# A change to a kernel

A Trainium2 kernel in raw Bass for eight cores. Each change is traced through the code before it is run; then its result is given, and at the end why.

## The inputs

From the reference program:

~~~python
kernel_name = 'mk_seq_preln_d2_jaxref_1024_8afe0c'
~~~

The reference program's inputs, by name, type and shape, before any split over the cores:

~~~text
L0_attn_x: float32 [8, 2048, 1024]
L0_attn_W_DQ: float32 [512, 64]
L0_attn_W_UQ: float32 [64, 512]
L0_attn_W_DKV: float32 [1024, 64]
L0_attn_W_UKV: float32 [128, 1024]
L0_attn_W_QR: float32 [64, 64]
L0_attn_W_KR: float32 [64, 64]
L0_attn_W_O: float32 [64, 64]
L0_attn_q_norm_w: float32 [64]
L0_attn_k_norm_w: float32 [64]
L0_ffn_weight: float32 [1024, 1024]
L1_attn_W_dq: float32 [256, 1024]
L1_attn_W_uq: float32 [1024, 256]
L1_attn_W_dkv: float32 [256, 1024]
L1_attn_W_uk: float32 [1024, 256]
L1_attn_W_uv: float32 [1024, 256]
L1_attn_W_o: float32 [1024, 1024]
L1_ffn_W1: float32 [1024, 4096]
L1_ffn_b1: float32 [4096]
L1_ffn_quantum_phases: float32 [4096]
L1_ffn_quantum_weights_real: float32 [4096]
L1_ffn_quantum_weights_imag: float32 [4096]
L1_ffn_W2: float32 [4096, 1024]
L1_ffn_b2: float32 [1024]
~~~

## The kernel

This version passes the check below. Parts that the changes do not touch are left out, as marked.

~~~python
import math
import numpy as np
import concourse.bass as bass
import concourse.mybir as mybir
from concourse.bass_utils import run_bass_kernel_spmd
F32 = mybir.dt.float32
BF16 = mybir.dt.bfloat16
AF = mybir.ActivationFunctionType
OP = mybir.AluOpType
AX = mybir.AxisListType
T = 2048
D = 1024
NCH = 8
NQ = 4
QW = 512
NKC = 16
HD = 64
RMS_EPS = 1.1920929e-07
LN_EPS = 1e-5
DFF = 4096
# ... lines 21 to 26 stand in the diff
SBANK = (0, 1, 4, 5)
PBANK = (2, 3, 7)
class Sig:
    def __init__(self, nc, name, counted, known):
        self.sem = nc.semaphore(name).__enter__()
# ... lines 32 to 37 stand in the diff
        self.n += 16
        self.counted[(self.name, *step)] = self.n
        return self.sem, 16
    def at(self, *step):
        return self.sem, self.known[(self.name, *step)] if self.known else 1
def blocks():
    return [(h, qq, kc) for h in range(16) for qq in range(NQ) for kc in range(4 * qq + 4)]
BLK = blocks()
# ... lines 46 to 51 left out
class Kernel:
    def __init__(self, known):
        self.nc = bass.Bass("TRN2", target_bir_lowering=False)
        self.counted = {}
# ... lines 56 to 58 left out
    def sig(self, name):
        return Sig(self.nc, name, self.counted, self.known)
    def declare_dram(self):
        self.dr = {}
        for name, shape, dt in (
# ... lines 64 to 69 left out
                ("wuv1", [D, 256], F32), ("wo1T", [D, D], F32), ("w1p", [DFF, D], F32),
                ("w2", [DFF, D], F32), ("b1", [32, 128], F32), ("th1", [32, 128], F32),
                ("qwr", [32, 128], F32), ("qwi", [32, 128], F32), ("b2", [8, 128], F32),
                ("ident", [128, 128], F32), ("mask", [128, 4 * QW], BF16),
                ("identb", [128, 128], BF16), ("all1", [128, 128], F32),
                ("one1", [1, 128], F32), ("ones2b", [128, 2], F32), ("onesb2", [2, 128], F32)):
            self.dr[name] = self.nc.dram_tensor(name, shape, dt, kind="ExternalInput").ap()
        self.y_out = self.nc.dram_tensor("y_out", [T, D], F32, kind="ExternalOutput").ap()
    def sb(self, name, shape, dt=F32):
        return self.nc.alloc_sbuf_tensor(name, list(shape), dt)
    def ov(self, name, shape, dt, off):
# ... lines 81 to 87 stand in the diff
        self.I128 = self.sb("I128", [128, 128])
        self.ALL1 = self.sb("ALL1", [128, 128])
        self.ONES2B = self.sb("ONES2B", [128, 2])
        self.ONESB2 = self.sb("ONESB2", [2, 128])
        self.ONE1 = self.sb("ONE1", [1, 128])
        self.SM = self.sb("SM", [128, 64])
        self.ROWS = self.sb("ROWS", [2, QW])
        self.SC = [self.sb(f"SC_{i}", [128, QW]) for i in range(4)]
        self.RBF = self.sb("RBF", [128, QW])
        self.TMPE = self.sb("TMPE", [128, QW])
        self.I128B = self.sb("I128B", [128, 128], BF16)
        self.VEC = self.sb("VECL", [128, 192])
        self.TR32 = self.sb("TR32", [32, 128])
        self.base = self.nc.sbuf_top - 104 * K
        self.PS = [self.nc.alloc_psum_tensor(f"PS{i}", [128, QW], F32) for i in range(8)]
# ... lines 103 to 145 left out
        self.CKV = [self.ov(f"CKV{i}", [128, T], F32, i * 8 * K) for i in range(2)]
        self.UU = [self.ov(f"UU{i}", [128, T], F32, 16 * K + i * 8 * K) for i in range(2)]
        self.WA = [self.ov(f"L1W{i}", [128, T], F32, 48 * K + i * 8 * K) for i in range(2)]
        self.WUQT = self.ov("WUQT", [128, T], F32, 94 * K)
        self.QP = self.ov("QP", [128, T], F32, 48 * K)
        self.KHD = self.ov("KHD", [128, T], F32, 56 * K)
        self.VFA1 = self.ov("VFA1", [128, T], F32, 64 * K)
        self.VFB1 = self.ov("VFB1", [128, T], F32, 72 * K)
        self.XNH = self.ov("XNH", [128, 8 * QW], BF16, 0)
# ... lines 155 to 165 stand in the diff
        self.const_ld = self.sig("const_ld")
        self.w0a_ld = self.sig("w0a_ld")
        self.diag_ld = self.sig("diag_ld")
        self.wpa_ld, self.wpb_ld = self.sig("wpa_ld"), self.sig("wpb_ld")
        self.wtr_ld = [self.sig(f"wtr_ld{i}") for i in range(2)]
# ... lines 171 to 179 stand in the diff
        for i in range(16):
            e.dma_start(out=self.TM[i][:], in_=self.dr["x_in"][128 * i:128 * (i + 1), :]).then_inc(*self.x_ld[i].up16("x"))
        e.dma_start(out=self.I128[:, :], in_=self.dr["ident"][:, :]).then_inc(*self.ident_ld.up16("i"))
        for nm, dst in (("mask", self.MSK), ("all1", self.ALL1), ("one1", self.ONE1), ("ones2b", self.ONES2B),
                        ("onesb2", self.ONESB2), ("identb", self.I128B)):
            e.dma_start(out=dst[:, :], in_=self.dr[nm][:, :]).then_inc(*self.const_ld.up16("all"))
    def pe_entry(self, e):
        e.wait_ge(*self.ident_ld.at("i"))
        for c in range(NCH):
            for g in range(4):
# ... lines 190 to 192 left out
                for j in range(4):
                    tt = 4 * g + j
                    if c == 0:
                        e.wait_ge(*self.x_ld[tt].at("x"))
# ... lines 197 to 199 left out
    def dve_entry(self, e):
        for c in range(NCH):
            for g in range(4):
                n = 4 * c + g
                e.wait_ge(*self.pe.at("xT", n))
                e.tensor_copy(self.X[c][:, QW * g:QW * (g + 1)], self.PS[g % 2][:]).then_inc(*self.dve.up("x", n))
    def pe_ln(self, e, ln, qq):
        cols = slice(QW * qq, QW * (qq + 1))
        if qq:
            e.wait_ge(*self.act.at("ln_m2", ln, qq - 1))
        for c in range(NCH):
            e.matmul(self.PS[4][:], self.ALL1[:], self.X[c][:, cols], start=(c == 0), stop=(c == 7)).then_inc(*self.pe.up("ln_s", ln, qq, c))
            e.wait_ge(*self.act.at("ln_sq", ln, qq, c))
            e.matmul(self.PS[5][:], self.ALL1[:], self.SC[c % 2][:], start=(c == 0), stop=(c == 7)).then_inc(*self.pe.up("ln_q", ln, qq, c))
    def act_ln(self, e, ln, qq):
        cols = slice(QW * qq, QW * (qq + 1))
        for c in range(NCH):
# ... lines 217 to 220 left out
            e.activation(self.SC[c % 2][:], self.X[c][:, cols], AF.Square).then_inc(*self.act.up("ln_sq", ln, qq, c))
        e.wait_ge(*self.pe.at("ln_q", ln, qq, 7))
        e.activation(self.MU[:, cols], self.PS[4][:], AF.Identity, scale=1.0 / D).then_inc(*self.act.up("mu", ln, qq))
        if qq:
            e.wait_ge(*self.act.at("rb", ln, qq - 1))
        e.activation(self.SC[2][:], self.PS[5][:], AF.Identity, scale=1.0 / D).then_inc(*self.act.up("ln_m2", ln, qq))
        e.wait_ge(*self.act.at("mu", ln, qq))
        e.activation(self.SC[3][:], self.MU[:, cols], AF.Square).then_inc(*self.act.up("ln_mu2", ln, qq))
# ... lines 229 to 231 left out
        e.activation(self.RBC[:, cols], self.SC[3][:], AF.Exp, scale=-0.5).then_inc(*self.act.up("rb", ln, qq))
    def dve_ln(self, e, ln, qq):
        e.wait_ge(*self.act.at("ln_mu2", ln, qq))
        e.tensor_tensor(self.SC[2][:], self.SC[2][:], self.SC[3][:], OP.subtract).then_inc(*self.dve.up("ln_sub", ln, qq))
        e.wait_ge(*self.dve.at("ln_sub", ln, qq))
        e.tensor_single_scalar(self.SC[2][:], self.SC[2][:], LN_EPS, OP.add).then_inc(*self.dve.up("ln_var", ln, qq))
    def pe_head(self, e, L, h, kt, qt, vt, rows):
        half = h % 2
        hs_ctx, hs_z = (HI, LO) if half else (LO, HI)
        for qq in range(NQ):
# ... lines 242 to 244 left out
            for kc in range(kcmax + 2):
                if kc < kcmax:
# ... lines 247 to 255 left out
                    mm.then_inc(*self.pe.up("S", L, n))
# ... lines 257 to 268 left out
    def pe_ctx(self, e, L, w):
# ... lines 270 to 273 left out
        e.matmul(self.PS[6][hs_ctx, :], self.I128[hs_z, hs_z], self.RBF[hs_z, :], start=True, stop=True).then_inc(*self.pe.up("rzT", L, w))
    def act_head(self, e, L, h, col):
# ... lines 276 to 279 left out
        for qq in range(NQ):
            kcmax = 4 * qq + 4
            w = 4 * h + qq
            for kc in range(kcmax):
# ... lines 284 to 286 left out
                e.wait_ge(*self.pe.at("S", L, n))
                e.activation(self.E32[kc % 3][:], self.PS[SBANK[n % 4]][:], AF.Exp, bias=negc).then_inc(*self.act.up("exp", L, n))
# ... lines 289 to 291 left out
            e.activation(self.TMPE[hs_z, :], self.PS[PBANK[w % 3]][hs_z, :], AF.Ln).then_inc(*self.act.up("lnz", L, w))
            e.wait_ge(*self.act.at("lnz", L, w))
            e.activation(self.RBF[hs_z, :], self.TMPE[hs_z, :], AF.Exp, scale=-1.0).then_inc(*self.act.up("rz", L, w))
# ... lines 295 to 300 left out
    def dve_ctx(self, e, L, w):
        h, qq = w // 4, w % 4
# ... lines 303 to 305 left out
        e.tensor_copy(self.RBF[hs, :], self.PS[6][hs, :]).then_inc(*self.dve.up("rzc", L, w))
        e.wait_ge(*self.dve.at("rzc", L, w))
        e.tensor_tensor(self.TMPE[hs, :], self.PS[PBANK[w % 3]][hs, :], self.RBF[hs, :], OP.mult).then_inc(*self.dve.up("ctx", L, w))
        e.wait_ge(*self.dve.at("ctx", L, w))
        e.tensor_tensor(x, x, self.TMPE[hs, :], OP.add).then_inc(*self.dve.up("xadd", L, w))
    def dve_bound(self, e, L, h, qt, kt, col):
        e.tensor_reduce(self.SC[0][:, 0:1], qt[:, 0:T], AX.X, OP.max, apply_absolute_value=True).then_inc(*self.dve.up("bq", L, h))
        e.tensor_reduce(self.SC[0][:, 1:2], kt[:, 0:T], AX.X, OP.max, apply_absolute_value=True).then_inc(*self.dve.up("bk", L, h))
        e.wait_ge(*self.act.at("bnorm", L, h))
        e.tensor_tensor(self.SC[0][:, 6:7], self.SC[0][:, 4:5], self.SC[0][:, 5:6], OP.mult).then_inc(*self.dve.up("bprod", L, h))
        e.wait_ge(*self.dve.at("bprod", L, h))
        e.tensor_scalar(self.SM[:, col:col + 1], self.SC[0][:, 6:7], 43.0, -1.0, OP.min, OP.mult).then_inc(*self.dve.up("negc", L, h))
# ... lines 318 to 325 left out
    def sp_l0a(self, e):
        for nm, dst, cols in (("wdq", self.W_DQ, 64), ("wuqT", self.W_UQ, 64), ("wdkv", self.W_DKV, 64), ("wukvT", self.W_UKV, 128)):
            for ch in range(self.dr[nm].shape[0] // 128):
                e.dma_start(out=dst[:, cols * ch:cols * (ch + 1)], in_=self.dr[nm][128 * ch:128 * (ch + 1), :]).then_inc(*self.w0a_ld.up16("all"))
        for hs in (LO, HI):
            for nm, dst in (("wqrT", self.W_QR), ("wkrT", self.W_KR), ("woT", self.W_O)):
                e.dma_start(out=dst[hs, :], in_=self.dr[nm][:, :]).then_inc(*self.w0a_ld.up16("all"))
            for nm, col in (("qnw", 0), ("knw", 1)):
                e.dma_start(out=self.SM[hs, col:col + 1], in_=self.dr[nm][0:1, :]).then_inc(*self.w0a_ld.up16("all"))
        e.wait_ge(*self.dve.at("diag"))
        for tn, c0 in ((self.EQT, 0), (self.EKT, 64), (self.WOE2, 128)):
            e.dma_start(out=tn[64:128, 64:128], in_=self.STG[:, c0:c0 + 64]).then_inc(*self.diag_ld.up16("all"))
# ... lines 338 to 360 left out
        for tn, c0 in ((self.EQT, 0), (self.EKT, 64), (self.WOE2, 128)):
# ... lines 362 to 459 left out
    def dve_l0a(self, e, c):
        if c:
            e.wait_ge(*self.pe.at("PV", 0, 80 * c - 1))
        for i in range(11):
# ... lines 464 to 473 left out
                    e.tensor_copy(self.VFB[:, 128 * kc + 64:128 * (kc + 1)], self.PS[2 + kc % 2][:, 64:128]).then_inc(*self.dve.up("V", c, kc))
# ... lines 475 to 480 left out
            if 2 <= i <= 9:
# ... lines 482 to 484 left out
                rb = self.RSBP[k % 2]
# ... lines 486 to 573 left out
        for tt in range(16):
# ... lines 575 to 588 left out
        for qq in range(NQ):
# ... lines 590 to 614 left out
            e.tensor_copy(self.AT[m][:], self.PS[2][0:128, 0:256]).then_inc(*self.dve.up("at", m))
# ... lines 616 to 650 left out
        for tt in range(16):
# ... lines 652 to 675 left out
        for qq in range(NQ):
# ... lines 677 to 709 left out
    def pool_l0f(self, e):
        e.wait_ge(*self.pe.at("vef", 1, 1))
        e.wait_ge(*self.act.at("rb", 1, 3))
        for tt in range(16):
            cols = slice(128 * tt, 128 * (tt + 1))
            for ci in range(4):
# ... lines 716 to 719 left out
                e.wait_ge(*self.pool.at("xs", tt, ci))
                e.tensor_tensor(d, d, self.RBC[:, cols], OP.mult).then_inc(*self.pool.up("xt", 1, tt, ci))
        for qq in range(NQ):
            cols = slice(QW * qq, QW * (qq + 1))
            e.wait_ge(*self.dve.at("rab", qq))
            for cp in range(0, NCH, 2):
# ... lines 726 to 731 left out
                for j in range(2):
                    d = self.XN[:, QW * j:QW * (j + 1)]
                    e.tensor_tensor(d, self.X[cp + j][:, cols], self.MU[:, cols], OP.subtract).then_inc(*self.pool.up("qs", qq, cp, j))
                    e.wait_ge(*self.pool.at("qs", qq, cp, j))
                    e.tensor_tensor(d, d, self.RBC[:, cols], OP.mult).then_inc(*self.pool.up("qn", qq, cp, j))
# ... lines 737 to 741 left out
            for m in range(NCH):
                e.wait_ge(*self.dve.at("ff0", qq, m))
                e.tensor_tensor(self.X[m][:, cols], self.X[m][:, cols], self.SC[2 + m % 2][:], OP.add).then_inc(*self.pool.up("ff0", qq, m))
    def act_l0f(self, e):
        e.wait_ge(*self.dve.at("sm30"))
        for qq in range(NQ):
            for cp in range(0, NCH, 2):
# ... lines 749 to 753 left out
                e.activation(self.U[:], self.XN[:], AF.Identity, bias=self.SM[:, 30:31], scale=1.0).then_inc(*self.act.up("u", qq, cp))
                e.wait_ge(*self.act.at("u", qq, cp))
                e.activation(self.R[:], self.U[:], AF.Copy).then_inc(*self.act.up("r", qq, cp))
    def sp_l1a(self, e):
        e.wait_ge(*self.act.at("rb", 2, 3))
        e.wait_ge(*self.pool.at("ff0", 3, 7))
        for nm, dst in (("wdq1T", self.WA[0]), ("wdkv1T", self.WA[1])):
            for ch in range(8):
                e.dma_start(out=dst[:, 256 * ch:256 * (ch + 1)], in_=self.dr[nm][128 * ch:128 * (ch + 1), :]).then_inc(*self.w1a_ld.up16("down"))
        for ch in range(2):
            e.dma_start(out=self.WUQT[:, 1024 * ch:1024 * (ch + 1)], in_=self.dr["wuq1T"][128 * ch:128 * (ch + 1), :]).then_inc(*self.w1b_ld.up16("up"))
        for k, (nm, nch) in enumerate((("b1", 32), ("b2", 8), ("qwr", 32), ("th1", 32), ("qwi", 32))):
            if k:
                e.wait_ge(*self.pe.at("vecT", k - 1))
            e.dma_start(out=self.TR32[0:nch, :], in_=self.dr[nm][0:nch, :]).then_inc(*self.tr_ld.up16(k))
    def pe_l1a_down(self, e):
        e.wait_ge(*self.w1a_ld.at("down"))
        for qq in range(NQ):
# ... lines 772 to 779 left out
    def dve_l1a_down(self, e):
        for qq in range(NQ):
            cols = slice(QW * qq, QW * (qq + 1))
            for c in range(NCH):
# ... lines 784 to 787 left out
                e.tensor_tensor(self.SC[0][:], self.X[c][:, cols], self.MU[:, cols], OP.subtract).then_inc(*self.dve.up("xs1", qq, c))
                e.wait_ge(*self.dve.at("xs1", qq, c))
                e.tensor_tensor(self.SC[0][:], self.SC[0][:], self.RBC[:, cols], OP.mult).then_inc(*self.dve.up("xn1", qq, c))
# ... lines 791 to 802 left out
    def pe_l1a(self, e, c):
# ... lines 804 to 808 left out
        if c == 2:
            for k, (c0, nch) in enumerate(((64, 32), (96, 8), (104, 32), (0, 32), (32, 32))):
# ... lines 811 to 813 left out
                e.transpose(self.PS[7][0:128, 0:nch], self.TR32[0:nch, :], self.I128[0:nch, 0:nch]).then_inc(*self.pe.up("vecT", k))
        for qq in range(NQ):
# ... lines 816 to 818 left out
        for qq in range(NQ):
# ... lines 820 to 823 left out
        for kc in range(NKC):
# ... lines 825 to 840 left out
        for qq in range(NQ):
            e.wait_ge(*self.pe.at("q1", c, qq))
            e.tensor_copy(self.QP[:, QW * qq:QW * (qq + 1)], self.PS[2 + qq][:]).then_inc(*self.dve.up("q1", c, qq))
        for qq in range(NQ):
            e.wait_ge(*self.pe.at("k1", c, qq))
            e.tensor_copy(self.KHD[:, QW * qq:QW * (qq + 1)], self.PS[2 + qq][:]).then_inc(*self.dve.up("k1", c, qq))
        for kc in range(NKC):
# ... lines 848 to 862 left out
    def dve_l1f_prologue(self, e):
        V, S = self.VEC, self.SC[1]
        for k, (c0, nch) in enumerate(((64, 32), (96, 8), (104, 32), (0, 32), (32, 32))):
            e.wait_ge(*self.pe.at("vecT", k))
            e.tensor_copy(V[:, c0:c0 + nch], self.PS[7][0:128, 0:nch]).then_inc(*self.dve.up("vec", k))
        e.wait_ge(*self.dve.at("vec", 4))
        e.tensor_copy(S[:, 96:128], V[:, 0:32]).then_inc(*self.dve.up("tsin"))
        e.wait_ge(*self.dve.at("tsin"))
        e.tensor_copy(V[:, 136:168], S[:, 96:128]).then_inc(*self.dve.up("ts2"))
# ... lines 872 to 874 left out
        e.tensor_scalar(V[:, 136:168], S[:, 96:128], 1.0, PI_F / 2.0, OP.mult, OP.add).then_inc(*self.dve.up("ts3"))
        e.wait_ge(*self.dve.at("ts3"))
        self.dve_rred(e, 136, "cos")
        e.wait_ge(*self.act.at("cos"))
        e.tensor_tensor(self.SC[2][:, 32:64], self.SC[2][:, 0:32], V[:, 32:64], OP.mult)
        e.tensor_tensor(self.SC[3][:, 32:64], self.SC[3][:, 0:32], V[:, 104:136], OP.mult).then_inc(*self.dve.up("ph_a"))
        e.wait_ge(*self.dve.at("ph_a"))
        e.tensor_tensor(self.SC[2][:, 32:64], self.SC[2][:, 32:64], self.SC[3][:, 32:64], OP.add).then_inc(*self.dve.up("ph_b"))
        e.wait_ge(*self.dve.at("ph_b"))
        e.scalar_tensor_tensor(V[:, 32:64], self.SC[2][:, 32:64], 0.1, V[:, 32:64], OP.mult, OP.mult)
# ... lines 885 to 902 stand in the diff
        e.scalar_tensor_tensor(V[:, c0:c0 + 32], S[:, 64:96], -TPI_LO, V[:, c0:c0 + 32], OP.mult, OP.add).then_inc(*self.dve.up(nm, "lo"))
        e.wait_ge(*self.dve.at(nm, "lo"))
    def act_l1f_prologue(self, e):
        e.wait_ge(*self.dve.at("sin", "lo"))
        e.activation(self.SC[2][:, 0:32], self.VEC[:, 136:168], AF.Sin).then_inc(*self.act.up("sin"))
        e.wait_ge(*self.dve.at("cos", "lo"))
        e.activation(self.SC[3][:, 0:32], self.VEC[:, 136:168], AF.Sin).then_inc(*self.act.up("cos"))
# ... lines 910 to 1113 stand in the diff
        e.wait_ge(*self.dve.at("x", 31))
        for qq in range(NQ):
            self.pe_ln(e, 0, qq)
        self.pe_l0a_weights(e)
        e.wait_ge(*self.act.at("rb", 0, 3))
        for c in range(NCH):
            self.pe_l0a(e, c)
        e.wait_ge(*self.dve.at("xadd", 0, 63))
        for qq in range(NQ):
            self.pe_ln(e, 1, qq)
        e.wait_ge(*self.act.at("rb", 1, 3))
        self.pe_l0f(e)
        e.wait_ge(*self.pool.at("ff0", 3, 7))
        for qq in range(NQ):
            self.pe_ln(e, 2, qq)
        e.wait_ge(*self.act.at("rb", 2, 3))
        self.pe_l1a_down(e)
        for c in range(NCH):
            self.pe_l1a(e, c)
        e.wait_ge(*self.dve.at("xadd", 1, 63))
        for qq in range(NQ):
# ... lines 1135 to 1141 stand in the diff
            self.act_ln(e, 0, qq)
        for c in range(NCH):
            self.act_l0a(e, c)
        e.wait_ge(*self.dve.at("xadd", 0, 63))
        for qq in range(NQ):
            self.act_ln(e, 1, qq)
        self.act_l0f(e)
        e.wait_ge(*self.pool.at("ff0", 3, 7))
        for qq in range(NQ):
            self.act_ln(e, 2, qq)
        for c in range(NCH):
            self.act_l1a(e, c)
        e.wait_ge(*self.dve.at("xadd", 1, 63))
        for qq in range(NQ):
            self.act_ln(e, 3, qq)
        self.act_l1f(e)
    def run_dve(self, e):
        self.dve_entry(e)
        for qq in range(NQ):
            self.dve_ln(e, 0, qq)
        e.wait_ge(*self.act.at("rb", 0, 3))
# ... lines 1163 to 1165 left out
        for qq in range(NQ):
            self.dve_ln(e, 1, qq)
        e.wait_ge(*self.act.at("rb", 1, 3))
        self.dve_l0f(e)
        for qq in range(NQ):
            self.dve_ln(e, 2, qq)
        e.wait_ge(*self.act.at("rb", 2, 3))
        self.dve_l1a_down(e)
        for c in range(NCH):
            self.dve_l1a(e, c)
        for qq in range(NQ):
# ... lines 1177 to 1183 stand in the diff
        self.pool_l0f(e)
        self.pool_l1f(e)
    def run_sp(self, e):
        self.sp_entry(e)
        self.sp_l0a(e)
# ... lines 1189 to 1195 stand in the diff
            block.tensor(self.run_pe)
            block.vector(self.run_dve)
            block.scalar(self.run_act)
            block.gpsimd(self.run_pool)
            block.sync(self.run_sp)
        return self.nc
def build_program():
    first = Kernel({})
    first.build()
    return Kernel(first.counted).build()
# ... lines 1206 to 1265 left out
def kernel(**inputs):
    nc = _get_nc()
    in_maps = [_host_inputs(inputs, c) for c in range(8)]
    res = run_bass_kernel_spmd(nc, in_maps, core_ids=list(range(8)))
    return np.stack([r["y_out"] for r in res.results]).astype(np.float32)
~~~

## The check

Each version is built for the chip and then run in the instruction-level simulator with its race detector on. The run must end, and the outputs must be finite and agree with the reference within bounds. A version can fail by a data race, a semaphore race, a deadlock, NaN or inf, wrong values, a read of memory that it has not written, or a refusal by the build. The simulator fills memory that was never written with NaN and refuses most reads of bytes that still belong to an earlier tile.

## Change 1, to the kernel above

~~~diff
--- before.py
+++ after.py
@@ -21,6 +21,9 @@
 FCW = 128
 NFC = DFF // FCW
 PI_F = float(np.float32(math.pi))
+MAGIC = 12582912.0
+INV2PI = float(np.float32(1.0 / (2.0 * math.pi)))
+SIN_SCALE = 6.2831845
 TPI_HI = float(np.float32(2.0 * math.pi))
 TPI_LO = float(np.float32(2.0 * math.pi - float(np.float32(2.0 * math.pi))))
 LO, HI = slice(0, 64), slice(64, 128)
@@ -32,6 +35,7 @@
         self.name, self.counted, self.known, self.n = name, counted, known, 0
     def up(self, *step):
         self.n += 1
+        assert (self.name, *step) not in self.counted
         self.counted[(self.name, *step)] = self.n
         return self.sem, 1
     def up16(self, *step):
@@ -81,7 +85,8 @@
         return self.nc.alloc_sbuf_tensor_at(name, list(shape), dt, offset=self.base + off)
     def allocate(self):
         K = 1024
-        self.X = [self.sb(f"X{c}", [128, T]) for c in range(NCH)]
+        self.XA = self.sb("XA", [128, NCH, T])
+        self.X = [self.XA[:, c, :] for c in range(NCH)]
         self.MU = self.sb("MU", [128, T])
         self.RBC = self.sb("RBC", [128, T])
         self.E32 = [self.sb(f"E32_{i}", [128, QW]) for i in range(3)]
@@ -155,11 +160,12 @@
         self.XNL = self.ov("XNL", [128, 8 * QW], BF16, 8 * K)
         self.ACH = self.ov("ACH", [128, 32 * QW], BF16, 16 * K)
         self.ACL = self.ov("ACL", [128, 32 * QW], BF16, 48 * K)
-        self.W1F = [self.ov(f"W1F{i}", [128, 1024], F32, 80 * K + i * 4096) for i in range(2)]
-        self.WH = [self.ov(f"W1H{i}", [128, 1024], BF16, 88 * K + i * 4096) for i in range(2)]
-        self.WL = [self.ov(f"W1L{i}", [128, 1024], BF16, 90 * K + i * 4096) for i in range(2)]
-        self.W2F = [self.ov(f"W2F{i}", [128, 1024], F32, 96 * K + i * 4096) for i in range(2)]
-        self.XO = [self.ov(f"XO{i}", [128, 1024], F32, 40 * K + i * 4096) for i in range(2)]
+        self.WF = [self.ov(f"WF{i}", [128, 1024], F32, 80 * K + i * 4096) for i in range(3)]
+        self.WH = [self.ov(f"WH{i}", [128, 1024], BF16, 92 * K + i * 2048) for i in range(3)]
+        self.WL = [self.ov(f"WL{i}", [128, 1024], BF16, 98 * K + i * 2048) for i in range(3)]
+        self.TB = [self.E32[0], self.E32[1], self.E32[2], self.RBF]
+        self.FB = [self.TMPE, self.SC[0]]
+        self.XT = [self.SC[1], self.SC[2]]
     def signals(self):
         self.x_ld = [self.sig(f"x_ld{i}") for i in range(16)]
         self.ident_ld = self.sig("ident_ld")
@@ -171,9 +177,8 @@
         self.rowr_ld = self.sig("rowr_ld")
         self.w1a_ld, self.w1b_ld = self.sig("w1a_ld"), self.sig("w1b_ld")
         self.tr_ld = self.sig("tr_ld")
-        self.w1f_ld = [self.sig(f"w1f_ld{i}") for i in range(2)]
-        self.w2f_ld = [self.sig(f"w2f_ld{i}") for i in range(2)]
-        self.y_st = [self.sig(f"y_st{i}") for i in range(2)]
+        self.wf_ld = [self.sig(f"wf_ld{i}") for i in range(3)]
+        self.y_st = self.sig("y_st")
         self.pe, self.dve = self.sig("pe_step"), self.sig("dve_step")
         self.act, self.pool = self.sig("act_step"), self.sig("pool_step")
     def sp_entry(self, e):
@@ -885,18 +890,12 @@
         e.scalar_tensor_tensor(V[:, 0:32], V[:, 64:96], 0.1, V[:, 0:32], OP.mult, OP.add).then_inc(*self.dve.up("th"))
         e.wait_ge(*self.dve.at("th"))
         self.dve_rred(e, 0, "theta")
+        e.tensor_single_scalar(V[:, 0:32], V[:, 0:32], INV2PI, OP.mult).then_inc(*self.dve.up("turns"))
     def dve_rred(self, e, c0, nm):
         V, S = self.VEC, self.SC[1]
-        e.tensor_scalar(S[:, 0:32], V[:, c0:c0 + 32], 1.0 / (2 * math.pi), 8.5, OP.mult, OP.add).then_inc(*self.dve.up(nm, "t"))
+        e.tensor_single_scalar(S[:, 0:32], V[:, c0:c0 + 32], INV2PI, OP.mult).then_inc(*self.dve.up(nm, "t"))
         e.wait_ge(*self.dve.at(nm, "t"))
-        e.tensor_copy(S[:, 32:64], S[:, 0:32]).then_inc(*self.dve.up(nm, "c"))
-        e.wait_ge(*self.dve.at(nm, "c"))
-        for k in (8.0, 4.0, 2.0, 1.0):
-            e.tensor_scalar(S[:, 64:96], S[:, 32:64], k, k, OP.is_ge, OP.mult).then_inc(*self.dve.up(nm, "b", k))
-            e.wait_ge(*self.dve.at(nm, "b", k))
-            e.tensor_tensor(S[:, 32:64], S[:, 32:64], S[:, 64:96], OP.subtract).then_inc(*self.dve.up(nm, "s", k))
-            e.wait_ge(*self.dve.at(nm, "s", k))
-        e.scalar_tensor_tensor(S[:, 64:96], S[:, 0:32], -8.0, S[:, 32:64], OP.add, OP.subtract).then_inc(*self.dve.up(nm, "n"))
+        e.tensor_scalar(S[:, 64:96], S[:, 0:32], MAGIC, MAGIC, OP.add, OP.subtract).then_inc(*self.dve.up(nm, "n"))
         e.wait_ge(*self.dve.at(nm, "n"))
         e.scalar_tensor_tensor(V[:, c0:c0 + 32], S[:, 64:96], -TPI_HI, V[:, c0:c0 + 32], OP.mult, OP.add).then_inc(*self.dve.up(nm, "hi"))
         e.wait_ge(*self.dve.at(nm, "hi"))
@@ -910,204 +909,236 @@
     def sp_l1f(self, e):
         e.wait_ge(*self.pe.at("v1", 7, 15))
         e.wait_ge(*self.pe.at("PV", 1, 639))
+        for g in range(64 * NQ):
+            qq, stage, i = g // 64, g // 32 % 2, g % 32
+            if g >= 3:
+                e.wait_ge(*self.dve.at("wl", g - 3))
+            src = self.dr["w2" if stage else "w1p"]
+            e.dma_start(out=self.WF[g % 3][:], in_=src[128 * i:128 * (i + 1), :]).then_inc(*self.wf_ld[g % 3].up16(g))
+            if qq and g % 64 in (16, 22, 28, 34):
+                self.sp_y(e, 4 * (qq - 1) + (g % 64 - 16) // 6)
+        for tt in range(12, 16):
+            self.sp_y(e, tt)
+        e.wait_ge(*self.y_st.at(15))
+    def sp_y(self, e, tt):
+        e.wait_ge(*self.act.at("yT", tt))
+        e.wait_ge(*self.dve.at("yT", tt))
+        e.dma_start(out=self.y_out[128 * tt:128 * (tt + 1), :].rearrange("p (c j) -> p c j", c=NCH),
+                    in_=self.XA[:, :, 128 * tt:128 * (tt + 1)]).then_inc(*self.y_st.up16(tt))
+    def act_wh(self, e, g):
+        if g < 64 * NQ:
+            e.wait_ge(*self.wf_ld[g % 3].at(g))
+            if g >= 3:
+                e.wait_ge(*self.pe.at("tile", g - 3))
+            e.activation(self.WH[g % 3][:], self.WF[g % 3][:], AF.Copy).then_inc(*self.act.up("wh", g))
+    def dve_wl(self, e, g):
+        if g < 64 * NQ:
+            e.wait_ge(*self.act.at("wh", g))
+            e.tensor_tensor(self.WL[g % 3][:], self.WF[g % 3][:], self.WH[g % 3][:], OP.subtract).then_inc(*self.dve.up("wl", g))
+    def act_turns(self, e, qq, fc):
+        n = NFC * qq + fc
+        e.wait_ge(*self.pe.at("tile", 64 * qq + fc))
+        if n >= 4:
+            e.wait_ge(*self.pool.at("acl", n - 4))
+        e.activation(self.TB[n % 4][:], self.PS[fc % 4][:], AF.Identity, bias=self.VEC[:, fc:fc + 1],
+                     scale=0.1 * INV2PI).then_inc(*self.act.up("turns", n))
+    def act_sine(self, e, n):
+        e.wait_ge(*self.dve.at("frac", n))
+        e.activation(self.TB[n % 4][:], self.FB[n % 2][:], AF.Sin, scale=SIN_SCALE).then_inc(*self.act.up("sine", n))
+    def act_ach(self, e, n):
+        qq, fc = n // NFC, n % NFC
+        e.wait_ge(*self.dve.at("a", n))
+        if qq and fc == 0:
+            e.wait_ge(*self.pe.at("tile", 64 * qq - 1))
+        e.activation(self.ACH[:, QW * fc:QW * (fc + 1)], self.TB[n % 4][:], AF.Copy).then_inc(*self.act.up("ach", n))
+    def act_xnh(self, e, qq, c):
+        e.wait_ge(*(self.pool.at("xnb", qq, c) if qq or c % 2 else self.dve.at("xnb", qq, c)))
+        if qq:
+            e.wait_ge(*self.pe.at("tile", 64 * qq - 33))
+        e.activation(self.XNH[:, QW * c:QW * (c + 1)], self.XT[c % 2][:], AF.Copy).then_inc(*self.act.up("xnh", qq, c))
+    def act_y(self, e, tt):
+        e.wait_ge(*self.pe.at("yT", tt))
+        e.activation(self.XA[:, 0:4, 128 * tt:128 * (tt + 1)], self.PS[4 + 2 * (tt % 2)][:].rearrange("p (c j) -> p c j", c=4),
+                     AF.Copy).then_inc(*self.act.up("yT", tt))
+    def dve_y(self, e, tt):
+        e.wait_ge(*self.pe.at("yT", tt))
+        e.tensor_copy(self.XA[:, 4:8, 128 * tt:128 * (tt + 1)],
+                      self.PS[5 + 2 * (tt % 2)][:].rearrange("p (c j) -> p c j", c=4)).then_inc(*self.dve.up("yT", tt))
+    def act_l1f(self, e):
+        for g in range(2):
+            self.act_wh(e, g)
+        for c in range(NCH):
+            self.act_xnh(e, 0, c)
+        for g in range(64 * NQ):
+            qq, stage, i = g // 64, g // 32 % 2, g % 32
+            n = NFC * qq + i
+            if stage == 0:
+                if i:
+                    self.act_turns(e, qq, i - 1)
+                self.act_wh(e, g + 2)
+                if i > 1:
+                    self.act_ach(e, n - 2)
+                if i:
+                    self.act_sine(e, n - 1)
+                if qq and i in (12, 18, 24, 30):
+                    self.act_y(e, 4 * (qq - 1) + (i - 12) // 6)
+            else:
+                if i == 0:
+                    self.act_turns(e, qq, 31)
+                self.act_wh(e, g + 2)
+                if i == 0:
+                    self.act_ach(e, n + 30)
+                    self.act_sine(e, n + 31)
+                if i == 1:
+                    self.act_ach(e, n + 30)
+                if qq + 1 < NQ and 3 <= i < 11:
+                    self.act_xnh(e, qq + 1, i - 3)
+        for tt in range(12, 16):
+            self.act_y(e, tt)
+    def dve_frac(self, e, n):
+        e.wait_ge(*self.act.at("turns", n))
+        if n >= 2:
+            e.wait_ge(*self.act.at("sine", n - 2))
+        e.tensor_scalar(self.FB[n % 2][:], self.TB[n % 4][:], MAGIC, MAGIC, OP.add, OP.subtract).then_inc(*self.dve.up("whole", n))
+        e.wait_ge(*self.dve.at("whole", n))
+        e.tensor_tensor(self.FB[n % 2][:], self.TB[n % 4][:], self.FB[n % 2][:], OP.subtract).then_inc(*self.dve.up("frac", n))
+    def dve_a(self, e, n):
+        fc = n % NFC
+        t = self.TB[n % 4]
+        e.wait_ge(*self.act.at("sine", n))
+        e.scalar_tensor_tensor(t[:], t[:], self.VEC[:, 32 + fc:33 + fc], self.PS[fc % 4][:], OP.mult, OP.add).then_inc(*self.dve.up("q", n))
+        e.wait_ge(*self.dve.at("q", n))
+        e.tensor_scalar(t[:], t[:], self.VEC[:, 64 + fc:65 + fc], 0.0, OP.add, OP.max).then_inc(*self.dve.up("a", n))
+    def dve_l1f(self, e):
+        for g in range(2):
+            self.dve_wl(e, g)
+        for c in range(0, NCH, 2):
+            self.xn_first(e, self.dve, c)
+        for g in range(64 * NQ):
+            qq, stage, i = g // 64, g // 32 % 2, g % 32
+            n = NFC * qq + i
+            if stage == 0:
+                if i:
+                    self.dve_frac(e, n - 1)
+                self.dve_wl(e, g + 2)
+                if i:
+                    self.dve_a(e, n - 1)
+                if qq and i in (12, 18, 24, 30):
+                    self.dve_y(e, 4 * (qq - 1) + (i - 12) // 6)
+            else:
+                if i == 0:
+                    self.dve_frac(e, n + 31)
+                self.dve_wl(e, g + 2)
+                if i == 0:
+                    self.dve_a(e, n + 31)
+                if i == 31:
+                    for m in range(NCH):
+                        x = self.X[m][:, QW * qq:QW * (qq + 1)]
+                        e.wait_ge(*self.pe.at("h2m", qq, m))
+                        e.scalar_tensor_tensor(x, self.PS[m][:], self.VEC[:, 96 + m:97 + m], x, OP.add, OP.add).then_inc(*self.dve.up("res", qq, m))
+        for tt in range(12, 16):
+            self.dve_y(e, tt)
+    def xn_first(self, e, own, c):
+        self.xn(e, own, 0, c)
+    def xn(self, e, own, qq, c):
+        cols = slice(QW * qq, QW * (qq + 1))
+        t = self.XT[c % 2]
+        if c >= 2:
+            e.wait_ge(*own.at("xnl", qq, c - 2))
+        elif qq == 1:
+            e.wait_ge(*self.dve.at("xnl", 0, 6))
+        e.tensor_tensor(t[:], self.X[c][:, cols], self.MU[:, cols], OP.subtract).then_inc(*own.up("xna", qq, c))
+        e.wait_ge(*own.at("xna", qq, c))
+        e.tensor_tensor(t[:], t[:], self.RBC[:, cols], OP.mult).then_inc(*own.up("xnb", qq, c))
+        e.wait_ge(*own.at("xnb", qq, c))
+        e.wait_ge(*self.act.at("xnh", qq, c))
+        e.tensor_tensor(self.XNL[:, QW * c:QW * (c + 1)], t[:], self.XNH[:, QW * c:QW * (c + 1)], OP.subtract).then_inc(*own.up("xnl", qq, c))
+    def pool_l1f(self, e):
+        e.wait_ge(*self.act.at("rb", 3, 3))
+        for c in range(1, NCH, 2):
+            self.xn_first(e, self.pool, c)
         for qq in range(NQ):
             for fc in range(NFC):
                 n = NFC * qq + fc
-                if fc >= 2:
-                    e.wait_ge(*self.dve.at("w1l", n - 2))
-                elif qq:
-                    e.wait_ge(*self.dve.at("w1l", n - 2))
-                e.dma_start(out=self.W1F[fc % 2][:], in_=self.dr["w1p"][128 * fc:128 * (fc + 1), :]).then_inc(*self.w1f_ld[fc % 2].up16(n))
-            for kc in range(NFC):
-                n = NFC * qq + kc
-                if kc >= 2:
-                    e.wait_ge(*self.dve.at("w2l", n - 2))
-                else:
-                    if qq:
-                        e.wait_ge(*self.dve.at("w2l", n - 2))
-                e.dma_start(out=self.W2F[kc % 2][:], in_=self.dr["w2"][128 * kc:128 * (kc + 1), :]).then_inc(*self.w2f_ld[kc % 2].up16(n))
-    def act_wsplit(self, e, which, n):
-        i = n % 2
-        if which == 1:
-            e.wait_ge(*self.w1f_ld[i].at(n))
-            if n >= 2:
-                e.wait_ge(*(self.pe.at("h1", n - 2) if n % NFC >= 2 else self.pe.at("h2", n - 2)))
-            e.activation(self.WH[i][:], self.W1F[i][:], AF.Copy).then_inc(*self.act.up("w1h", n))
-        else:
-            e.wait_ge(*self.w2f_ld[i].at(n))
-            e.wait_ge(*(self.pe.at("h2", n - 2) if n % NFC >= 2 else self.pe.at("h1", n - n % NFC + 30 + n % NFC)))
-            e.activation(self.WH[i][:], self.W2F[i][:], AF.Copy).then_inc(*self.act.up("w2h", n))
-    def dve_wsplit(self, e, which, n):
-        i = n % 2
-        if which == 1:
-            e.wait_ge(*self.act.at("w1h", n))
-            e.tensor_tensor(self.WL[i][:], self.W1F[i][:], self.WH[i][:], OP.subtract).then_inc(*self.dve.up("w1l", n))
-        else:
-            e.wait_ge(*self.act.at("w2h", n))
-            e.tensor_tensor(self.WL[i][:], self.W2F[i][:], self.WH[i][:], OP.subtract).then_inc(*self.dve.up("w2l", n))
-    def act_l1f(self, e):
+                e.wait_ge(*self.act.at("ach", n))
+                e.tensor_tensor(self.ACL[:, QW * fc:QW * (fc + 1)], self.TB[n % 4][:], self.ACH[:, QW * fc:QW * (fc + 1)], OP.subtract).then_inc(*self.pool.up("acl", n))
+            if qq + 1 < NQ:
+                for c in range(NCH):
+                    self.xn(e, self.pool, qq + 1, c)
+    def pe_l1f(self, e):
         for qq in range(NQ):
             for fc in range(NFC):
-                n = NFC * qq + fc
-                if fc + 1 < NFC:
-                    self.act_wsplit(e, 1, n + 1)
-                if fc == NFC - 2:
-                    self.act_wsplit(e, 2, NFC * qq)
-                bank = self.PS[fc % 4]
-                e.wait_ge(*self.pe.at("h1", n))
-                if n:
-                    e.wait_ge(*self.act.at("relu", n - 1))
-                e.activation(self.SC[0][:], bank[:], AF.Identity, bias=self.VEC[:, fc:fc + 1], scale=0.1).then_inc(*self.act.up("arg", n))
-                e.activation(self.SC[1][:], bank[:], AF.Identity, bias=self.VEC[:, 64 + fc:65 + fc], scale=1.0).then_inc(*self.act.up("hid", n))
-                e.wait_ge(*self.pool.at("wrap", n))
-                e.activation(self.SC[2][:], self.SC[0][:], AF.Sin).then_inc(*self.act.up("sine", n))
-                e.wait_ge(*self.dve.at("q", n))
-                if fc == 0 and qq:
-                    e.wait_ge(*self.pe.at("h2", NFC * qq - 1))
-                e.activation(self.ACH[:, QW * fc:QW * (fc + 1)], self.SC[0][:], AF.Relu)
-                e.activation(self.SC[3][:], self.SC[0][:], AF.Relu).then_inc(*self.act.up("relu", n))
-            for kc in range(NFC):
-                n = NFC * qq + kc
-                if kc + 1 < NFC:
-                    self.act_wsplit(e, 2, n + 1)
-                if qq + 1 < NQ and kc == 30:
-                    self.act_wsplit(e, 1, NFC * (qq + 1))
-    def dve_l1f(self, e):
-        e.wait_ge(*self.w1f_ld[0].at(0))
-        e.tensor_copy(self.WH[0][:], self.W1F[0][:]).then_inc(*self.dve.up("w1h0"))
-        e.wait_ge(*self.dve.at("w1h0"))
-        e.tensor_tensor(self.WL[0][:], self.W1F[0][:], self.WH[0][:], OP.subtract).then_inc(*self.dve.up("w1l", 0))
-        for qq in range(NQ):
-            cols = slice(QW * qq, QW * (qq + 1))
-            if qq == 0:
-                for c in range(NCH):
-                    self.dve_xn(e, 0, c)
-            for fc in range(NFC):
-                n = NFC * qq + fc
-                if fc + 1 < NFC:
-                    self.dve_wsplit(e, 1, n + 1)
-                if fc == NFC - 2:
-                    self.dve_wsplit(e, 2, NFC * qq)
-                if n:
-                    e.wait_ge(*self.pool.at("acl", n - 1))
-                e.wait_ge(*self.act.at("arg", n))
-                e.tensor_scalar(self.SC[2][:], self.SC[0][:], PI_F, TPI_HI, OP.is_ge, OP.mult).then_inc(*self.dve.up("ge", n))
-                e.tensor_scalar(self.SC[3][:], self.SC[0][:], -PI_F, TPI_HI, OP.is_le, OP.mult).then_inc(*self.dve.up("le", n))
-                e.wait_ge(*self.dve.at("le", n))
-                e.tensor_tensor(self.SC[0][:], self.SC[0][:], self.SC[2][:], OP.subtract).then_inc(*self.dve.up("wrap", n))
-                e.wait_ge(*self.act.at("sine", n))
-                e.scalar_tensor_tensor(self.SC[0][:], self.SC[2][:], self.VEC[:, 32 + fc:33 + fc], self.SC[1][:], OP.mult, OP.add).then_inc(*self.dve.up("q", n))
-            for kc in range(NFC):
-                n = NFC * qq + kc
-                if kc + 1 < NFC:
-                    self.dve_wsplit(e, 2, n + 1)
-                if kc < NCH and qq + 1 < NQ:
-                    self.dve_xn(e, qq + 1, kc)
-                if qq + 1 < NQ and kc == 30:
-                    self.dve_wsplit(e, 1, NFC * (qq + 1))
-            for m in range(NCH):
-                e.wait_ge(*self.pe.at("h2m", qq, m))
-                e.scalar_tensor_tensor(self.X[m][:, cols], self.PS[m][:], 0.0, self.X[m][:, cols], OP.add, OP.add).then_inc(*self.dve.up("res", qq, m))
-        e.wait_ge(*self.dve.at("res", 3, 7))
-        for m in range(NCH):
-            for qq in range(NQ):
-                cols = slice(QW * qq, QW * (qq + 1))
-                e.tensor_scalar_add(self.X[m][:, cols], self.X[m][:, cols], self.VEC[:, 96 + m:97 + m]).then_inc(*self.dve.up("y", m, qq))
-    def dve_xn(self, e, qq, c):
-        cols = slice(QW * qq, QW * (qq + 1))
-        if qq:
-            e.wait_ge(*self.pe.at("h1", NFC * qq - 1))
-            if c == 0:
-                e.wait_ge(*self.act.at("relu", NFC * qq - 1))
-                e.wait_ge(*self.dve.at("q", NFC * qq - 1))
-        if c:
-            e.wait_ge(*self.dve.at("xnl", qq, c - 1))
-        e.tensor_tensor(self.SC[0][:], self.X[c][:, cols], self.MU[:, cols], OP.subtract).then_inc(*self.dve.up("xs2", qq, c))
-        e.wait_ge(*self.dve.at("xs2", qq, c))
-        e.tensor_tensor(self.SC[0][:], self.SC[0][:], self.RBC[:, cols], OP.mult).then_inc(*self.dve.up("xn2", qq, c))
-        e.wait_ge(*self.dve.at("xn2", qq, c))
-        e.tensor_copy(self.XNH[:, QW * c:QW * (c + 1)], self.SC[0][:]).then_inc(*self.dve.up("xnh", qq, c))
-        e.wait_ge(*self.dve.at("xnh", qq, c))
-        e.tensor_tensor(self.XNL[:, QW * c:QW * (c + 1)], self.SC[0][:], self.XNH[:, QW * c:QW * (c + 1)], OP.subtract).then_inc(*self.dve.up("xnl", qq, c))
-    def pool_l1f(self, e):
-        for qq in range(NQ):
-            for fc in range(NFC):
-                n = NFC * qq + fc
-                e.wait_ge(*self.dve.at("wrap", n))
-                e.tensor_tensor(self.SC[0][:], self.SC[0][:], self.SC[3][:], OP.add).then_inc(*self.pool.up("wrap", n))
-                e.wait_ge(*self.act.at("relu", n))
-                e.tensor_tensor(self.ACL[:, QW * fc:QW * (fc + 1)], self.SC[3][:], self.ACH[:, QW * fc:QW * (fc + 1)], OP.subtract).then_inc(*self.pool.up("acl", n))
-    def pe_l1f(self, e):
-        for qq in range(NQ):
-            for fc in range(NFC):
-                n = NFC * qq + fc
-                bank = self.PS[fc % 4]
-                if fc >= 4:
-                    e.wait_ge(*self.act.at("hid", n - 4))
-                elif qq:
-                    e.wait_ge(*self.dve.at("res", qq - 1, fc))
-                for kc in range(8):
-                    for pi in range(3):
-                        if kc == 0:
-                            if pi == 0:
-                                e.wait_ge(*(self.act.at("w1h", n) if n else self.dve.at("w1h0")))
-                            if pi == 2:
-                                e.wait_ge(*self.dve.at("w1l", n))
-                        if fc == 0 and pi < 2:
-                            e.wait_ge(*self.dve.at("xnl" if pi else "xnh", qq, kc))
-                        w = (self.WH, self.WH, self.WL)[pi][n % 2]
-                        a = (self.XNH, self.XNL, self.XNH)[pi]
-                        mm = e.matmul(bank[:], w[:, FCW * kc:FCW * (kc + 1)], a[:, QW * kc:QW * (kc + 1)],
-                                      start=(kc == 0 and pi == 0), stop=(kc == 7 and pi == 2))
-                mm.then_inc(*self.pe.up("h1", n))
-            for kc in range(NFC):
-                n = NFC * qq + kc
-                for m in range(NCH):
-                    for pi in range(3):
-                        if m == 0:
-                            if pi == 0:
-                                e.wait_ge(*self.act.at("w2h", n))
-                                e.wait_ge(*self.act.at("relu", n))
-                            if pi == 1:
-                                e.wait_ge(*self.pool.at("acl", n))
-                            if pi == 2:
-                                e.wait_ge(*self.dve.at("w2l", n))
-                        if kc == 0 and m < 4 and pi == 0:
-                            e.wait_ge(*self.act.at("hid", NFC * qq + 28 + m))
-                        if kc == 0 and m >= 4 and pi == 0 and qq:
-                            e.wait_ge(*self.dve.at("res", qq - 1, m))
-                        w = (self.WH, self.WH, self.WL)[pi][n % 2]
-                        a = (self.ACH, self.ACL, self.ACH)[pi]
-                        mm = e.matmul(self.PS[m][:], w[:, 128 * m:128 * (m + 1)], a[:, QW * kc:QW * (kc + 1)],
-                                      start=(kc == 0 and pi == 0), stop=(kc == 31 and pi == 2))
-                    if kc == 31:
-                        mm.then_inc(*self.pe.up("h2m", qq, m))
-                if kc < 31:
-                    mm.then_inc(*self.pe.up("h2", n))
-                else:
-                    self.pe.counted[("pe_step", "h2", n)] = self.pe.n
-    def pe_exit(self, e):
-        for tt in range(16):
-            for c in range(NCH):
-                if tt == 0:
-                    e.wait_ge(*self.dve.at("res", 3, c))
-                else:
-                    e.wait_ge(*self.dve.at("yT", tt - 1, c))
-                e.wait_ge(*self.dve.at("y", c, tt // 4))
-                e.transpose(self.PS[c][:, 0:128], self.X[c][:, 128 * tt:128 * (tt + 1)], self.I128[:]).then_inc(*self.pe.up("yT", tt, c))
-    def dve_exit(self, e):
-        for tt in range(16):
-            if tt >= 2:
-                e.wait_ge(*self.y_st[tt % 2].at(tt - 2))
-            for c in range(NCH):
-                e.wait_ge(*self.pe.at("yT", tt, c))
-                e.tensor_copy(self.XO[tt % 2][:, 128 * c:128 * (c + 1)], self.PS[c][:, 0:128]).then_inc(*self.dve.up("yT", tt, c))
-    def sp_exit(self, e):
-        for tt in range(16):
-            e.wait_ge(*self.dve.at("yT", tt, 7))
-            e.dma_start(out=self.y_out[128 * tt:128 * (tt + 1), :], in_=self.XO[tt % 2][:]).then_inc(*self.y_st[tt % 2].up16(tt))
-        for i in range(2):
-            e.wait_ge(*self.y_st[i].at(14 + i))
+                self.pe_up(e, qq, fc)
+                if qq and fc in (11, 17, 23, 29):
+                    self.pe_y(e, 4 * (qq - 1) + (fc - 11) // 6)
+            for kc in range(2):
+                self.pe_down(e, qq, kc, range(4, 8))
+            for kc in range(2):
+                self.pe_down(e, qq, kc, range(4))
+            for kc in range(2, NFC):
+                self.pe_down(e, qq, kc, range(8))
+        for tt in range(12, 16):
+            self.pe_y(e, tt)
+    def pe_up(self, e, qq, fc):
+        g, n = 64 * qq + fc, NFC * qq + fc
+        bank = self.PS[fc % 4]
+        if fc >= 4:
+            e.wait_ge(*self.dve.at("q", n - 4))
+        elif qq:
+            e.wait_ge(*self.dve.at("res", qq - 1, fc))
+        for kc in range(8):
+            for pi in range(3):
+                if kc == 0 and pi == 0:
+                    e.wait_ge(*self.act.at("wh", g))
+                if kc == 0 and pi == 2:
+                    e.wait_ge(*self.dve.at("wl", g))
+                if fc == 0 and pi == 0:
+                    e.wait_ge(*self.act.at("xnh", qq, kc))
+                if fc == 0 and pi == 1:
+                    e.wait_ge(*(self.pool if qq or kc % 2 else self.dve).at("xnl", qq, kc))
+                w = (self.WH, self.WH, self.WL)[pi][g % 3]
+                a = (self.XNH, self.XNL, self.XNH)[pi]
+                mm = e.matmul(bank[:], w[:, FCW * kc:FCW * (kc + 1)], a[:, QW * kc:QW * (kc + 1)],
+                              start=(kc == 0 and pi == 0), stop=(kc == 7 and pi == 2))
+        mm.then_inc(*self.pe.up("tile", g))
+    def pe_down(self, e, qq, kc, ms):
+        g, n = 64 * qq + 32 + kc, NFC * qq + kc
+        for m in ms:
+            for pi in range(3):
+                if m == ms[0] and pi == 0:
+                    e.wait_ge(*self.act.at("wh", g))
+                    e.wait_ge(*self.act.at("ach", n))
+                if m == ms[0] and pi == 1:
+                    e.wait_ge(*self.pool.at("acl", n))
+                if m == ms[0] and pi == 2:
+                    e.wait_ge(*self.dve.at("wl", g))
+                if kc == 0 and pi == 0:
+                    if m < 4:
+                        e.wait_ge(*self.dve.at("q", NFC * qq + 28 + m))
+                    elif qq:
+                        e.wait_ge(*self.act.at("yT", 4 * qq - 1))
+                        e.wait_ge(*self.dve.at("yT", 4 * qq - 1))
+                w = (self.WH, self.WH, self.WL)[pi][g % 3]
+                a = (self.ACH, self.ACL, self.ACH)[pi]
+                mm = e.matmul(self.PS[m][:], w[:, 128 * m:128 * (m + 1)], a[:, QW * kc:QW * (kc + 1)],
+                              start=(kc == 0 and pi == 0), stop=(kc == 31 and pi == 2))
+            if kc == 31:
+                mm.then_inc(*self.pe.up("h2m", qq, m))
+                if m == 7:
+                    self.pe.counted[("pe_step", "tile", g)] = self.pe.n
+            elif m == (7 if kc >= 2 else 3):
+                mm.then_inc(*self.pe.up("tile", g))
+    def pe_y(self, e, tt):
+        for c in range(NCH):
+            if tt % 4 == 0:
+                e.wait_ge(*self.dve.at("res", tt // 4, c))
+            if tt >= 2 and c == 0:
+                e.wait_ge(*self.act.at("yT", tt - 2))
+            if tt >= 2 and c == 4:
+                e.wait_ge(*self.dve.at("yT", tt - 2))
+            mm = e.transpose(self.PS[4 + 2 * (tt % 2) + c // 4][:, 128 * (c % 4):128 * (c % 4 + 1)],
+                             self.X[c][:, 128 * tt:128 * (tt + 1)], self.I128[:])
+        mm.then_inc(*self.pe.up("yT", tt))
     def run_pe(self, e):
         self.pe_entry(e)
         e.wait_ge(*self.const_ld.at("all"))
@@ -1135,7 +1166,6 @@
             self.pe_ln(e, 3, qq)
         e.wait_ge(*self.act.at("rb", 3, 3))
         self.pe_l1f(e)
-        self.pe_exit(e)
     def run_act(self, e):
         e.wait_ge(*self.dve.at("x", 31))
         for qq in range(NQ):
@@ -1177,7 +1207,6 @@
             self.dve_ln(e, 3, qq)
         e.wait_ge(*self.act.at("rb", 3, 3))
         self.dve_l1f(e)
-        self.dve_exit(e)
     def run_pool(self, e):
         for c in range(NCH):
             self.pool_l0a(e, c)
@@ -1189,7 +1218,6 @@
         self.sp_l0f(e)
         self.sp_l1a(e)
         self.sp_l1f(e)
-        self.sp_exit(e)
     def build(self):
         self.signals()
         with self.nc.Block() as block:
~~~

### Trace

1. The hunks, in order:
 - Constants `MAGIC`, `INV2PI`, `SIN_SCALE`.
 - An `assert` in `up` against a repeated step name.
 - X becomes slices of one `XA` [128, 8, T].
 - Overlays `WF` (80K, three slots), `WH` (92K), `WL` (98K); `TB` on E32/RBF, `FB` on TMPE/SC[0], `XT` on SC[1]/SC[2]. `W2F` and `XO` go.
 - Signals `wf_ld[3]` and one `y_st`.
 - `dve_rred` rounds with MAGIC; VEC 0:32 is turned into turns.
 - `*_l1f` is rewritten for all five engines. Transposes go through banks 4 to 7 and back into XA.
 - The `*_exit` functions are removed.

2. Memory. XA is 8 × 2048 × 4 = 64 KiB per partition, as the eight X tensors were. WF ends at 80 + 12 = 92K, WH at 92 + 6 = 98K and WL at 98 + 6 = 104K, the end of the overlay area. ACL ends at 48 + 32 = 80K. No overlap.

3. Arithmetic. Can the Sin input leave [-pi, pi]? `frac` is at most 0.5 in size, and 0.5 × 6.2831845 = 3.14159225, below pi. VEC column `fc` holds (theta + 0.1·b1)/2pi, range-reduced, and the scale is `0.1 * INV2PI`, so both terms are in turns. The `q` and `a` steps give max(sin·qw + h + b1, 0), with b1 at columns 64 to 95; `res` adds b2 from column 96 + m. The arithmetic holds.

4. Does anything order ACT's read of VEC[:, fc] after DVE's `"turns"`? ACT waits `pe.at("tile", 0)`, and tile 0 waits `dve.at("wl", 0)`. `wl` comes in `dve_l1f`, after the prologue in DVE's increments. Closed.

5. Weight ring. SP load g waits `dve.at("wl", g - 3)`; `wl` waits `wh`, so both readers of the WF slot are done. `act_wh(g)` waits `pe.at("tile", g - 3)` for WH, and `wl(g)` inherits that for WL. For g = 3, slot 0 is freed by wl 0 and tile 0. For g = 255, tile 252 is needed. Each `wf_ld` semaphore has one DMA in flight, so no wait mixes completions. `y_st` is waited only at its full total, 256.

6. Can the up stage deadlock? At g = 1 ACT runs turns 0, wh 3, sine 0, and DVE runs frac 0, wl 3, a 0. Each wait meets something issued earlier on the other queue. Turns n waits acl n-4, whose ach was issued two or more trips before. At i = 12, `act_y` waits the `pe_y` placed after fc = 11, which needs wh 11, issued at i = 9. That part closes.

7. Can the turn into the down stage deadlock? At stage 1, i = 0, ACT runs turns 31, wh 34 (tile 31), ach 30, sine 31. DVE runs frac 31, wl 34, a 31. At i = 1, wh 35 waits tile 32, raised by `m == 3` of the second half of kc = 0. That half needs q 28 to 31, which are available from i = 0; kc = 1 of the first half needs only wh 33 and ach 1. After that ach 31 issues. No cycle.

 At kc = 31, `h2m` replaces the increment, and `counted` is set for the tile after m = 7. No step name is raised twice through `up` in the printed lines.

8. TB, FB and XT. The TB slot is freed by `pool.at("acl", n - 4)` and the FB slot by `sine n - 2`. XT[0] passes from DVE to Pool at qq = 1 through `self.dve.at("xnl", 0, 6)`. For later qq, Pool's waits on its own later counts cover `xnl`, and `act.at("xnh", ...)` covers ACT's read. XNH is rewritten after tile 64·qq - 33, the last up tile of the earlier qq. ACH is rewritten after tile 64·qq - 1.

9. XA written in place. `act_y` and `dve_y` write columns of tt after `pe.at("yT", tt)`, raised by the last of the eight transposes. TensorE's matmuls complete in program order by the Trainium skill's TensorE page, so all reads of these columns are over. The DMA maps XA[p, c, 128tt + j] to y[128tt + p, 128c + j], which is the required layout, and waits both writers.

10. Banks 0 to 3. `pe_up` waits `q` n-4, or `res` (qq-1, fc) for fc below 4. The down stage waits q 28 + m. Since q follows sine, which follows turns, ACT's read of the bank is also over. Closed.

11. Banks 4 to 7. `pe_y` writes `self.PS[4 + 2 * (tt % 2) + c // 4]`, while its guard is `self.dve.at("res", tt // 4, c)`. For c = 0 the bank is 4, but the wait is on res of m = 0, which reads PS[0]. PS[4] is read by res of m = 4. Is that covered otherwise?

 For tt = 0, 4 and 8 it is: `pe_y` follows `pe_up` of fc = 11, which waited `dve.at("wl", 64*qq + 11)`. DVE raises wl 64·qq + 2 after all eight `res` of the earlier qq, so every bank has been read.

12. The last block, tt = 12. It runs directly after `pe_down(e, 3, 31, range(8))`, with no `pe_up` between.
 - At c = 0, PE waits `dve.at("res", 3, 0)` and `act.at("yT", 10)`. The second was met in the up stage of qq = 3.
 - PE then transposes into PS[4][:, 0:128].
 - DVE is in `for m in range(NCH)` at i = 31 and has finished only m = 0 for certain. Its m = 4 step still has to read `self.PS[m][:]` with m = 4, the whole bank.
 - c = 1, 2 and 3 wait res 1, 2 and 3 and write more of PS[4]. None waits res 4.
 - At c = 4, PE waits res 4 and dve yT 10, then writes PS[5], which res 5 still has to read.

 No other wait closes the pair: `h2m` runs from PE to DVE, and the waits on wl, q and ach are all from before the residual adds. PE's write to PS[4] and DVE's read for res(3, 4) are unordered. The values would also suffer, because the transpose replaces the second-layer sums of rows 512 to 639. The Trainium skill's PSUM page calls for semaphore guarding by bank × quadrant, since TensorE writing a bank that VectorE reads is a collision.

13. Remaining tail. For tt = 13, banks 6 and 7 come after tt = 12's waits through res 7, so they are safe. tt = 14 and 15 wait yT of tt - 2. The store waits are complete.

14. Weighing. No deadlock, missing writer or illegal operand was found on the printed lines. The one fault is the unguarded reuse of PS[4] and PS[5] by `pe_y(12)` while DVE still has res(3, 4) and res(3, 5) to read them. It is present on every schedule, because no wait orders the pair. With the race detector on, the forecast is a data race in PSUM; wrong values would be its consequence.

Verdict before the run: it fails with a data race (chance of passing: 4 in 100).

### Result

The version failed with a data race.

~~~text
PsumBankConflict: PSUM bank conflict (core 0): DVE READ(PS4) and the earlier PE WRITE(PS4) both use PSUM bank 4, partitions 0-31, and nothing orders them: the earlier instruction is PE instruction #11295 and engine DVE is only synchronized with PE instructions through #11283.
Prior Instruction I-16729 :  PE Matmult out=[dt.float32@PS4_set+256:[[512, 128], [1, 128]]] in=[dt.float32@I128_set:[[128, 128], [1, 128]], dt.float32@XA_set+5632:[[16384, 128], [1, 128]]] start_tensor_calc=True stop_tensor_calc=True is_transpose=True tile_size=(128, 128) tile_position=(0, 0) 
Current Instruction I-22948 : DVE TensorScalarPtr out=[dt.float32@XA_set+9728:[[16384, 128], [1, 512]]] in=[dt.float32@PS4_set:[[512, 128], [1, 512]], dt.float32@VECL_set+100:[[192, 128], [1, 1]], dt.float32@XA_set+9728:[[16384, 128], [1, 512]]] op0=AluOpType.add reverse0=False op1=AluOpType.add reverse1=False apply_transpose=False is_tensor_scalar_addr=False is_scalar_tensor_tensor=True is_tensor_tensor_scan=False negate_second_output=False  update:S[dve_step]++1
~~~

## Trying a fix

Step 12 found this: after `pe_down(e, 3, 31, range(8))`, the transposes of `pe_y(12)` write PS4 (I-16729 at offset 256) having waited only for res 0 to 2, while I-22948, res(3, 4), still reads all of PS4. The guard must cover the bank's reader; waiting for res m = 7 covers banks 4 to 7.

~~~diff
--- before.py
+++ after.py
@@ -1131,6 +1131,6 @@
     def pe_y(self, e, tt):
         for c in range(NCH):
-            if tt % 4 == 0:
-                e.wait_ge(*self.dve.at("res", tt // 4, c))
+            if tt % 4 == 0 and c == 0:
+                e.wait_ge(*self.dve.at("res", tt // 4, 7))
             if tt >= 2 and c == 0:
                 e.wait_ge(*self.act.at("yT", tt - 2))
~~~

DVE raises the eight `res` counts in order, so the count of m = 7 covers every residual read of banks 4 to 7 and every write of X that the transposes read. It closes PS5 as well. No cycle arises: those adds need only `h2m`, raised before `pe_y(12)`. For tt = 0, 4 and 8 the count is already met. The remaining risk is a second fault behind the first, perhaps involving left-out lines. Chance of passing: 88 in 100.

The patched version passed the check.

The pass bears out the cause: with this guard the simulator reports no race, deadlock or wrong value; the patched version was not run on a chip. The patch cures the fault and keeps the whole change. It gives up a little overlap: tile 12's c = 0 to 3 need no add beyond m = 4, yet now wait for m = 5 to 7. Waiting at c = 0 for m = 4 and at c = 4 for m = 5, with the per-c waits kept, would be narrower (not run); without the wait for m = 5, the transpose of c = 4 could still write PS[5] before res(3, 5) has read it.

## Why change 1 failed

The deciding rule comes from the Trainium skill's PSUM page: TensorE and VectorE need ordering per bank and quadrant. It describes a hardware error and wrong reads when the two accesses collide, so a run on a chip could go wrong too (not run). Before the change `pe_exit` sent chunk c to `self.PS[c]` after waiting for `self.dve.at("res", 3, c)` at its first tile, so the index of the wait was also the index of the bank.

The trace in hindsight. The forecast was right, for the right cause, and step 12 decided it. Step 7 is too narrow in one place: kc = 1 of the first half needs not only `wh` 33 and `ach` 1 but also `acl` 1 and `wl` 33, as `pe_down` shows; both are issued before the down stage, so its conclusion stands. Step 11's reason for the earlier tiles holds: `wl` 64·qq + 2 follows all eight adds and precedes the `wl` that `pe_up` awaits at fc = 11. Step 12's second hazard, bank 5 against m = 5, is closed in the patched version too. The lost sums were not shown by a run. Step 4 rested on where the prologue is called, a line left out. The patched version's pass settles the deadlock doubts of steps 6 and 7 for the simulator.

To carry over. When transposes packed several to a PSUM bank take over banks holding accumulated results, compare each wait's index with the bank written as well as with the source chunk, and check the last block separately, where the waits of a following stage no longer cover it.
